# A change to a kernel

A Trainium2 kernel in Tile. Each change is traced through the code before it is run; then its result is given, and at the end why.

## The inputs

The reference program's inputs, by name, type and shape:

~~~text
L0_attn_a_x: float32 [2, 2048, 256]
L0_attn_a_gamma: float32 [256]
L0_attn_a_w_qkva: float32 [768, 256]
L0_attn_b_W_q: float32 [256, 1024]
L0_attn_b_W_k: float32 [256, 1024]
L0_attn_b_W_v: float32 [256, 1024]
L0_attn_b_W_o: float32 [1024, 256]
L0_ffn_W1: float32 [1024, 256]
L0_ffn_b1: float32 [1024]
L0_ffn_W2: float32 [256, 1024]
L0_ffn_b2: float32 [256]
~~~

## The kernel

This version passes the check below.

~~~python
from contextlib import ExitStack
import concourse.bass as bass
import concourse.tile as tile
from concourse import mybir
from concourse.masks import make_identity, make_upper_triangular
from concourse._compat import with_exitstack
FP = mybir.dt.float32
AF = mybir.ActivationFunctionType
ALU = mybir.AluOpType
AX = mybir.AxisListType
P = 128
B, T, D = 2, 2048, 256
ND = D // P
FF = 4 * D
NF = FF // P
H, DK = 16, 64
NPR = H * DK // P
NCH = B * T // P
CPB = T // P
BC = 4
BT = BC * P
NBLK = T // BT
CH = 64
HC = 2
HT = HC * P
LN_EPS = 1e-5
RMS_EPS = 1e-12
@with_exitstack
def kernel_body(
    ctx: ExitStack,
    tc: tile.TileContext,
    x: bass.AP,
    gamma: bass.AP,
    wqkva_t: bass.AP,
    w_q: bass.AP,
    w_k: bass.AP,
    w_v: bass.AP,
    w_o: bass.AP,
    w1_t: bass.AP,
    b1: bass.AP,
    w2_t: bass.AP,
    b2: bass.AP,
    out: bass.AP,
):
    nc = tc.nc
    xf = x.rearrange("b t d -> (b t) d")
    of = out.rearrange("b t d -> (b t) d")
    const = ctx.enter_context(tc.tile_pool(name="const", bufs=1))
    psum = ctx.enter_context(tc.tile_pool(name="psum", bufs=8, space=bass.MemoryType.PSUM))
    def bank(shape, name):
        return psum.tile(shape, FP, tag="ps", name=name)
    x_sb = const.tile([P, NCH, D], FP, name="x_sb")
    wqkva = const.tile([P, ND, 3 * D], FP, name="wqkva")
    gam = const.tile([P, ND], FP, name="gam")
    b1_sb = const.tile([P, NF], FP, name="b1_sb")
    b2_sb = const.tile([P, D], FP, name="b2_sb")
    w1 = const.tile([P, ND, FF], FP, name="w1")
    w2 = const.tile([P, NF, D], FP, name="w2")
    wq = const.tile([P, ND, H * DK], FP, name="wq")
    wk = const.tile([P, ND, H * DK], FP, name="wk")
    wv = const.tile([P, ND, H * DK], FP, name="wv")
    wo = const.tile([P, NPR, D], FP, name="wo")
    blocks = [b * CPB + k * BC for k in range(NBLK) for b in range(B)]
    def rows(ap, g0, n):
        return ap[g0 * P : (g0 + n) * P, :].rearrange("(c p) d -> p c d", p=P)
    for g0 in blocks:
        nc.sync.dma_start(out=x_sb[:, g0 : g0 + BC, :], in_=rows(xf, g0, BC))
    nc.gpsimd.dma_start(out=wqkva, in_=wqkva_t.rearrange("(c p) e -> p c e", p=P))
    nc.gpsimd.dma_start(out=gam, in_=gamma)
    nc.gpsimd.dma_start(out=w1, in_=w1_t.rearrange("(c p) e -> p c e", p=P))
    nc.gpsimd.dma_start(out=w2, in_=w2_t.rearrange("(c p) e -> p c e", p=P))
    nc.gpsimd.dma_start(out=b1_sb, in_=b1)
    nc.gpsimd.dma_start(out=b2_sb, in_=b2.partition_broadcast(P))
    for w_sb, w_in in ((wq, w_q), (wk, w_k), (wv, w_v), (wo, w_o)):
        nc.gpsimd.dma_start(out=w_sb, in_=w_in.rearrange("(c p) e -> p c e", p=P))
    ident = const.tile([P, P], FP, name="ident")
    make_identity(nc, ident)
    mask = const.tile([P, P], FP, name="mask")
    make_upper_triangular(nc, mask, val=1.0, diag=False)
    nc.gpsimd.affine_select(
        out=mask, in_=mask, compare_op=ALU.not_equal, fill=1.0, base=0,
        pattern=[[-1, P]], channel_multiplier=1,
    )
    mask2 = const.tile([P, CH], FP, name="mask2")
    for c in range(2):
        r = slice(c * CH, (c + 1) * CH)
        nc.gpsimd.tensor_copy(mask2[r, :], mask[r, r])
    ones = const.tile([P, P], FP, name="ones")
    nc.vector.memset(ones, 1.0)
    mhalf = const.tile([P, BC], FP, name="mhalf")
    nc.gpsimd.memset(mhalf, -0.5)
    def normed(pool, g0, n, rms=False):
        st = pool.tile([P, n, 6], FP, tag="st", name=f"st{g0}")
        mv = pool.tile([P, n, 2], FP, tag="mv", name=f"mv{g0}")
        rs = pool.tile([P, n], FP, tag="rs", name=f"rs{g0}")
        for c in range(n):
            nc.vector.bn_stats(st[:, c, :], x_sb[:, g0 + c, :])
            nc.vector.bn_aggr(mv[:, c, :], st[:, c, :])
        var = mv[:, :, 1]
        nc.gpsimd.tensor_scalar_add(rs, var, LN_EPS)
        nc.gpsimd.tensor_tensor(rs, rs, mhalf[:, :n], ALU.pow)
        if rms:
            ss = pool.tile([P, n], FP, tag="ss", name=f"ss{g0}")
            nc.gpsimd.tensor_tensor(ss, var, rs, ALU.mult)
            nc.gpsimd.tensor_tensor(ss, ss, rs, ALU.mult)
            nc.gpsimd.tensor_scalar(ss, ss, float(D), RMS_EPS * RMS_EPS, ALU.mult, ALU.max)
            nc.gpsimd.tensor_tensor(ss, ss, mhalf[:, :n], ALU.pow)
            nc.gpsimd.tensor_scalar_mul(ss, ss, float(D) ** 0.5)
            nc.gpsimd.tensor_tensor(rs, rs, ss, ALU.mult)
        xn = pool.tile([P, n, D], FP, tag="xn", name=f"xn{g0}")
        for c in range(n):
            nc.vector.tensor_scalar(
                xn[:, c, :], x_sb[:, g0 + c, :], mv[:, c, 0:1], rs[:, c : c + 1],
                ALU.subtract, ALU.mult,
            )
        xnT = pool.tile([P, ND, n * P], FP, tag="xnT", name=f"xnT{g0}")
        for d in range(ND):
            pt = bank([P, n * P], f"pt{g0}_{d}")
            for c in range(n):
                nc.tensor.transpose(
                    pt[:, c * P : (c + 1) * P], xn[:, c, d * P : (d + 1) * P], ident
                )
            if rms:
                nc.scalar.activation(xnT[:, d, :], pt, AF.Copy, scale=gam[:, d : d + 1])
            else:
                nc.scalar.copy(xnT[:, d, :], pt)
        return xnT
    def ternary(pool, w, name):
        wf = w.rearrange("p c e -> p (c e)")
        n = wf.shape[1]
        part = pool.tile([P, n // 64], FP, tag="part", name=f"part_{name}")
        nc.vector.tensor_reduce(
            part, wf.rearrange("p (a e) -> p a e", e=64), AX.X, ALU.add, apply_absolute_value=True
        )
        tot = pool.tile([P, 1], FP, tag="tot", name=f"tot_{name}")
        nc.vector.tensor_reduce(tot, part, AX.X, ALU.add)
        pm = bank([P, 1], f"pm_{name}")
        nc.tensor.matmul(pm, lhsT=ones, rhs=tot, start=True, stop=True)
        hs = pool.tile([P, 1], FP, tag="hs", name=f"hs_{name}")
        nc.vector.tensor_scalar(hs, pm, 1.0 / (P * n), 1e-8, ALU.mult, ALU.max)
        nc.vector.tensor_scalar_mul(hs, hs, 0.5)
        nhs = pool.tile([P, 1], FP, tag="nhs", name=f"nhs_{name}")
        nc.vector.tensor_scalar_mul(nhs, hs, -1.0)
        t = pool.tile([P, n], FP, tag="t", name=f"t_{name}")
        nc.vector.tensor_scalar(t, wf, hs, None, ALU.is_gt)
        nc.vector.scalar_tensor_tensor(t, wf, nhs, t, ALU.is_lt, ALU.subtract)
        nc.vector.tensor_tensor(t, wf, t, ALU.add)
        nc.vector.tensor_tensor(wf, wf, t, ALU.subtract)
    def scan_block(pool, g0, last):
        xnT = normed(pool, g0, BC, rms=True)
        for e in range(ND):
            ps = []
            for part in (2, 1, 0):
                pq = bank([P, BT], f"pq{g0}_{e}_{part}")
                col = part * D + e * P
                for d in range(ND):
                    nc.tensor.matmul(
                        pq, lhsT=wqkva[:, d, col : col + P], rhs=xnT[:, d, :],
                        start=(d == 0), stop=(d == ND - 1),
                    )
                ps.append(pq)
            pa, pkv, pq = ps
            a = pool.tile([P, BT], FP, tag="a", name=f"a{g0}_{e}")
            nc.scalar.activation(a, pa, AF.Sigmoid)
            sc = pool.tile([P, BT], FP, tag="sc", bufs=6, name=f"sc{g0}_{e}")
            before = last.get(e)
            nc.vector.tensor_tensor_scan(
                sc, a, pkv, 0.0 if before is None else before[:, BT - 1 : BT], ALU.mult, ALU.add
            )
            last[e] = sc
            y = pool.tile([P, BT], FP, tag="y", name=f"y{g0}_{e}")
            nc.vector.tensor_tensor(y, sc, pq, ALU.mult)
            py = bank([P, BC, P], f"py{g0}_{e}")
            for c in range(BC):
                nc.tensor.transpose(py[:, c, :], y[:, c * P : (c + 1) * P], ident)
            xs = x_sb[:, g0 : g0 + BC, e * P : (e + 1) * P]
            nc.vector.tensor_tensor(xs, xs, py, ALU.add)
    def ffn_block(pool, g0, store):
        xnT = normed(pool, g0, BC)
        hT = pool.tile([P, NF, BT], FP, tag="hT", name=f"hT{g0}")
        for f in range(NF):
            ph = bank([P, BT], f"ph{g0}_{f}")
            for d in range(ND):
                nc.tensor.matmul(
                    ph, lhsT=w1[:, d, f * P : (f + 1) * P], rhs=xnT[:, d, :],
                    start=(d == 0), stop=(d == ND - 1),
                )
            nc.scalar.activation(hT[:, f, :], ph, AF.Gelu, bias=b1_sb[:, f : f + 1])
        for c in range(0, BC, 2):
            po = bank([P, 2, D], f"po{g0}_{c}")
            for j in range(2):
                for f in range(NF):
                    nc.tensor.matmul(
                        po[:, j, :], lhsT=hT[:, f, (c + j) * P : (c + j + 1) * P], rhs=w2[:, f, :],
                        start=(f == 0), stop=(f == NF - 1),
                    )
            ob = pool.tile([P, 2, D], FP, tag="ob", name=f"ob{g0}_{c}")
            nc.vector.tensor_tensor(
                ob, po, b2_sb.unsqueeze(1).to_broadcast([P, 2, D]), ALU.add
            )
            xs = x_sb[:, g0 + c : g0 + c + 2, :]
            nc.gpsimd.tensor_tensor(xs, xs, ob, ALU.add)
        if store:
            nc.sync.dma_start(out=rows(of, g0, BC), in_=x_sb[:, g0 : g0 + BC, :])
    def attention(pool, state):
        halves = [slice(0, CH), slice(CH, P)]
        def feats(h, p):
            return slice(p * P + h * DK, p * P + (h + 1) * DK)
        steps = [(b, n) for n in range(CPB) for b in range(B)]
        d = [dict() for _ in steps]
        before = {}
        cur = {}
        def norm(s):
            b, n = steps[s]
            if n % HC == 0:
                cur[b] = normed(pool, b * CPB + n, HC)
            d[s]["xnT"] = cur[b]
            d[s]["o"] = (n % HC) * P
        def project_q(s):
            b, n = steps[s]
            if n % HC == 0:
                xnT = d[s]["xnT"]
                qT = pool.tile([P, NPR, HT], FP, tag="qT", bufs=2, name=f"qT{b}_{n}")
                for p0 in range(0, NPR, 2):
                    pq = bank([P, 2, HT], f"hq{b}_{n}_{p0}")
                    for j in range(2):
                        for e in range(ND):
                            nc.tensor.matmul(
                                pq[:, j, :], lhsT=wq[:, e, (p0 + j) * P : (p0 + j + 1) * P],
                                rhs=xnT[:, e, :], start=(e == 0), stop=(e == ND - 1),
                            )
                    nc.scalar.copy(qT[:, p0 : p0 + 2, :], pq)
                cur[b, "q"] = qT
            o = d[s]["o"]
            d[s]["qT"] = cur[b, "q"][:, :, o : o + P]
        def project(s, w, nm):
            b, n = steps[s]
            o = d[s]["o"]
            t = pool.tile([P, H * DK], FP, tag=nm, name=f"{nm}{b}_{n}")
            for h in range(2):
                pk = bank([P, 512], f"h{nm}{b}_{n}_{h}")
                for e in range(ND):
                    nc.tensor.matmul(
                        pk, lhsT=d[s]["xnT"][:, e, o : o + P], rhs=w[:, e, h * 512 : (h + 1) * 512],
                        start=(e == 0), stop=(e == ND - 1),
                    )
                nc.scalar.copy(t[:, h * 512 : (h + 1) * 512], pk)
            d[s][nm] = t
        def turned(src, s, nm):
            b, n = steps[s]
            t = pool.tile([P, NPR, P], FP, tag=nm, name=f"{nm}{b}_{n}")
            for g in range(2):
                pt = bank([P, 4, P], f"h{nm}{b}_{n}_{g}")
                for j in range(4):
                    nc.tensor.transpose(pt[:, j, :], src(4 * g + j), ident)
                nc.vector.tensor_copy(t[:, 4 * g : 4 * g + 4, :], pt)
            d[s][nm] = t
        mask8 = mask2.unsqueeze(1).to_broadcast([P, NPR, CH])
        def products(s, left, nm):
            b, n = steps[s]
            banks = [bank([P, NPR, CH], f"h{nm}{b}_{n}_{h}") for h in range(2)]
            for p in range(NPR):
                for c in range(2):
                    for h in range(2):
                        nc.tensor.matmul(
                            banks[h][halves[c], p, :], lhsT=d[s][left][halves[h], p, halves[c]],
                            rhs=d[s]["qT"][halves[h], p, halves[c]], start=True, stop=True,
                        )
            d[s][nm] = []
            for h in range(2):
                pm = pool.tile([P, NPR, CH], FP, tag=f"{nm}{h}", name=f"{nm}{b}_{n}_{h}")
                nc.vector.tensor_tensor(pm, banks[h], mask8, ALU.mult)
                d[s][nm].append(pm)
        def inter(s, sums, nm):
            b, n = steps[s]
            banks = [bank([P, NPR, CH], f"h{nm}{b}_{n}_{c}") for c in range(2)]
            for c in range(2):
                if d[s][sums][c] is None:
                    continue
                for p in range(NPR):
                    for h in range(2):
                        nc.tensor.matmul(
                            banks[c][halves[h], p, :], lhsT=d[s][sums][c][halves[h], p, :],
                            rhs=d[s]["qT"][halves[h], p, halves[c]],
                            start=(p == 0), stop=False, skip_group_check=True,
                        )
            d[s][nm + "b"] = banks
        def intra(s, sums, nat, pm, nm):
            b, n = steps[s]
            banks = d[s][nm + "b"]
            for p in range(NPR):
                for c in range(2):
                    for h in range(2):
                        nc.tensor.matmul(
                            banks[c][halves[h], p, :], lhsT=d[s][nat][halves[c], feats(h, p)],
                            rhs=d[s][pm][h][halves[c], p, :],
                            start=(d[s][sums][c] is None and p == 0), stop=True,
                            skip_group_check=True,
                        )
            t = pool.tile([P, NPR, P], FP, tag=nm, name=f"{nm}{b}_{n}")
            for c in range(2):
                nc.scalar.copy(t[:, :, halves[c]], banks[c])
            d[s][nm] = t
        def update(s, left, right, sums):
            b, n = steps[s]
            prev = before.get((b, sums))
            last = n == CPB - 1
            banks = [bank([P, NPR, DK], f"h{sums}{b}_{n}_{c}") for c in range(1 if last else 2)]
            for p in range(NPR):
                for c in range(len(banks)):
                    for h in range(2):
                        nc.tensor.matmul(
                            banks[c][halves[h], p, :], lhsT=d[s][left][halves[c], feats(h, p)],
                            rhs=d[s][right][halves[c], feats(h, p)], start=True, stop=True,
                        )
            d[s][sums] = [prev]
            for c in range(len(banks)):
                t = state.tile([P, NPR, DK], FP, tag=f"{sums}{b}", bufs=3, name=f"{sums}{b}_{n}_{c}")
                if prev is None:
                    nc.vector.tensor_copy(t, banks[c])
                else:
                    nc.vector.tensor_tensor(t, prev, banks[c], ALU.add)
                d[s][sums].append(t)
                prev = t
            before[b, sums] = prev
        def outward(s):
            b, n = steps[s]
            py = bank([P, D], f"hy{b}_{n}")
            for p in range(NPR):
                nc.tensor.matmul(
                    py, lhsT=d[s]["oT"][:, p, :], rhs=wo[:, p, :],
                    start=(p == 0), stop=(p == NPR - 1),
                )
            xs = x_sb[:, b * CPB + n, :]
            nc.vector.tensor_tensor(xs, xs, py, ALU.add)
        def keys(s):
            kN = d[s]["kN"]
            turned(lambda p: kN[:, p * P : (p + 1) * P], s, "kT")
        norm(0)
        norm(1)
        project(0, wk, "kN")
        project_q(0)
        project(0, wv, "vN")
        keys(0)
        update(0, "kN", "kN", "S")
        for s in range(len(steps) + 1):
            here, past, ahead = s < len(steps), s > 0, s + 1 < len(steps)
            if past:
                uN = d[s - 1]["uN"].rearrange("p a e -> p (a e)")
                d[s - 1]["uN"] = uN
                update(s - 1, "uN", "vN", "M")
            if here:
                inter(s, "S", "uT")
                products(s, "kT", "p1")
            if past:
                inter(s - 1, "M", "oT")
                products(s - 1, "uT", "p2")
            if s + 2 < len(steps):
                norm(s + 2)
            if ahead:
                project(s + 1, wk, "kN")
                project_q(s + 1)
            if here:
                intra(s, "S", "kN", "p1", "uT")
            if past:
                intra(s - 1, "M", "vN", "p2", "oT")
            if ahead:
                update(s + 1, "kN", "kN", "S")
            if ahead:
                project(s + 1, wv, "vN")
                keys(s + 1)
            if here:
                uT = d[s]["uT"]
                turned(lambda p: uT[:, p, :], s, "uN")
            if past:
                outward(s - 1)
                d[s - 1].clear()
    with tc.tile_pool(name="scan", bufs=2) as scan_pool, tc.tile_pool(name="ffn1", bufs=2) as ffn_pool:
        last = [{} for _ in range(B)]
        with tc.tile_pool(name="tern", bufs=2) as tern_pool:
            for i, g0 in enumerate(blocks):
                scan_block(scan_pool, g0, last[g0 // CPB])
                if i == 0:
                    ternary(tern_pool, w1, "w1")
                if i == 1:
                    ternary(tern_pool, w2, "w2")
        for g0 in blocks:
            ffn_block(ffn_pool, g0, store=False)
    with tc.tile_pool(name="attn", bufs=2) as attn_pool, tc.tile_pool(name="state", bufs=1) as state_pool:
        with tc.manual_schedule(engines={mybir.EngineType.PE}):
            attention(attn_pool, state_pool)
    with tc.tile_pool(name="ffn2", bufs=2) as ffn_pool:
        for g0 in blocks:
            ffn_block(ffn_pool, g0, store=True)
def kernel(**inputs):
    import numpy as _np
    import concourse.bacc as _bacc
    import concourse.tile as _tile
    from concourse import mybir as _mybir
    from concourse.bass_utils import run_bass_kernel_spmd as _run
    def given(name):
        return _np.asarray(inputs[name])
    laid_out = {
        "x": given("L0_attn_a_x"),
        "gamma": given("L0_attn_a_gamma").reshape(ND, P).T,
        "wqkva_t": given("L0_attn_a_w_qkva").T,
        "w_q": given("L0_attn_b_W_q"),
        "w_k": given("L0_attn_b_W_k"),
        "w_v": given("L0_attn_b_W_v"),
        "w_o": given("L0_attn_b_W_o"),
        "w1_t": given("L0_ffn_W1").T,
        "b1": given("L0_ffn_b1").reshape(NF, P).T,
        "w2_t": given("L0_ffn_W2").T,
        "b2": given("L0_ffn_b2"),
    }
    nc = _bacc.Bacc("TRN2", target_bir_lowering=False, num_devices=1)
    arrays, args = {}, []
    for name, a in laid_out.items():
        a = _np.ascontiguousarray(a)
        arrays[f"in_{name}_dram"] = a
        args.append(nc.dram_tensor(f"in_{name}_dram", a.shape, _mybir.dt.from_np(a.dtype), kind="ExternalInput").ap())
    out = nc.dram_tensor("out_0_dram", (B, T, D), _mybir.dt.float32, kind="ExternalOutput").ap()
    with _tile.TileContext(nc) as tc:
        kernel_body(tc, *args, out)
    r = _run(nc, [arrays], core_ids=[0])
    return r.results[0]["out_0_dram"]
~~~

## The check

Each version is built for the chip and then run in the instruction-level simulator with its race detector on. The run must end, and the outputs must be finite and agree with the reference within bounds. A version can fail by a data race, a semaphore race, a deadlock, NaN or inf, wrong values, a read of memory that it has not written, or a refusal by the build. The simulator fills memory that was never written with NaN and refuses most reads of bytes that still belong to an earlier tile. Tile gives a tile its slot at its first write; tiles of one tag take their slots in the order in which the code first writes them, while other ready work may be reordered; a deadlock over slots is found when the kernel is built. The race detector takes semaphore waits and drains, with what follows from them, as order. Queue order serves between TensorE's matmuls and transposes, except in the row-tile case below; on another engine it does not order a compute instruction's write after an earlier compute instruction's read, whatever the distance. It also counts as data races, when nothing orders them, two engines on one PSUM bank and 32-partition quadrant, reads included; two matmuls from different row tiles of one tiling mode into one bank and quadrant; and two Pool instructions in which different Q7 cores both read or both write the same 16 partitions, the cores being counted from each operand's start partition. A wait on an engine's compute instruction covers its earlier compute instructions. Most reads of SBUF or PSUM bytes last written under another tensor's name are refused, padding included.

## Change 1, to the kernel above

~~~diff
--- before.py
+++ after.py
@@ -1,4 +1,4 @@
-from contextlib import ExitStack
+from contextlib import ExitStack, contextmanager
 import concourse.bass as bass
 import concourse.tile as tile
 from concourse import mybir
@@ -22,7 +22,6 @@
 NBLK = T // BT
 CH = 64
 HC = 2
-HT = HC * P
 LN_EPS = 1e-5
 RMS_EPS = 1e-12
 @with_exitstack
@@ -46,9 +45,16 @@
     xf = x.rearrange("b t d -> (b t) d")
     of = out.rearrange("b t d -> (b t) d")
     const = ctx.enter_context(tc.tile_pool(name="const", bufs=1))
-    psum = ctx.enter_context(tc.tile_pool(name="psum", bufs=8, space=bass.MemoryType.PSUM))
-    def bank(shape, name):
-        return psum.tile(shape, FP, tag="ps", name=name)
+    banks_of = {}
+    def bank(shape, name, tag="ps"):
+        pool, bufs = banks_of[tag]
+        return pool.tile(shape, FP, tag=tag, bufs=bufs, name=name)
+    @contextmanager
+    def psum(name, **tags):
+        with tc.tile_pool(name=name, bufs=1, space=bass.MemoryType.PSUM) as pool:
+            banks_of.clear()
+            banks_of.update({tag: (pool, n) for tag, n in tags.items()})
+            yield
     x_sb = const.tile([P, NCH, D], FP, name="x_sb")
     wqkva = const.tile([P, ND, 3 * D], FP, name="wqkva")
     gam = const.tile([P, ND], FP, name="gam")
@@ -175,8 +181,9 @@
                 nc.tensor.transpose(py[:, c, :], y[:, c * P : (c + 1) * P], ident)
             xs = x_sb[:, g0 : g0 + BC, e * P : (e + 1) * P]
             nc.vector.tensor_tensor(xs, xs, py, ALU.add)
-    def ffn_block(pool, g0, store):
-        xnT = normed(pool, g0, BC)
+    def ffn_block(pool, g0, store, xnT=None):
+        if xnT is None:
+            xnT = normed(pool, g0, BC)
         hT = pool.tile([P, NF, BT], FP, tag="hT", name=f"hT{g0}")
         for f in range(NF):
             ph = bank([P, BT], f"ph{g0}_{f}")
@@ -202,7 +209,7 @@
             nc.gpsimd.tensor_tensor(xs, xs, ob, ALU.add)
         if store:
             nc.sync.dma_start(out=rows(of, g0, BC), in_=x_sb[:, g0 : g0 + BC, :])
-    def attention(pool, state):
+    def attention(pool, state, then):
         halves = [slice(0, CH), slice(CH, P)]
         def feats(h, p):
             return slice(p * P + h * DK, p * P + (h + 1) * DK)
@@ -214,34 +221,29 @@
             b, n = steps[s]
             if n % HC == 0:
                 cur[b] = normed(pool, b * CPB + n, HC)
-            d[s]["xnT"] = cur[b]
-            d[s]["o"] = (n % HC) * P
+            o = (n % HC) * P
+            d[s]["xnT"] = cur[b][:, :, o : o + P]
         def project_q(s):
             b, n = steps[s]
-            if n % HC == 0:
-                xnT = d[s]["xnT"]
-                qT = pool.tile([P, NPR, HT], FP, tag="qT", bufs=2, name=f"qT{b}_{n}")
-                for p0 in range(0, NPR, 2):
-                    pq = bank([P, 2, HT], f"hq{b}_{n}_{p0}")
-                    for j in range(2):
-                        for e in range(ND):
-                            nc.tensor.matmul(
-                                pq[:, j, :], lhsT=wq[:, e, (p0 + j) * P : (p0 + j + 1) * P],
-                                rhs=xnT[:, e, :], start=(e == 0), stop=(e == ND - 1),
-                            )
-                    nc.scalar.copy(qT[:, p0 : p0 + 2, :], pq)
-                cur[b, "q"] = qT
-            o = d[s]["o"]
-            d[s]["qT"] = cur[b, "q"][:, :, o : o + P]
+            t = pool.tile([P, NPR, P], FP, tag="qT", bufs=2, name=f"qT{b}_{n}")
+            for g in range(2):
+                pq = bank([P, 4, P], f"hq{b}_{n}_{g}")
+                for j in range(4):
+                    for e in range(ND):
+                        nc.tensor.matmul(
+                            pq[:, j, :], lhsT=wq[:, e, (4 * g + j) * P : (4 * g + j + 1) * P],
+                            rhs=d[s]["xnT"][:, e, :], start=(e == 0), stop=(e == ND - 1),
+                        )
+                nc.scalar.copy(t[:, 4 * g : 4 * g + 4, :], pq)
+            d[s]["qT"] = t
         def project(s, w, nm):
             b, n = steps[s]
-            o = d[s]["o"]
-            t = pool.tile([P, H * DK], FP, tag=nm, name=f"{nm}{b}_{n}")
+            t = pool.tile([P, H * DK], FP, tag=nm, bufs=2, name=f"{nm}{b}_{n}")
             for h in range(2):
                 pk = bank([P, 512], f"h{nm}{b}_{n}_{h}")
                 for e in range(ND):
                     nc.tensor.matmul(
-                        pk, lhsT=d[s]["xnT"][:, e, o : o + P], rhs=w[:, e, h * 512 : (h + 1) * 512],
+                        pk, lhsT=d[s]["xnT"][:, e, :], rhs=w[:, e, h * 512 : (h + 1) * 512],
                         start=(e == 0), stop=(e == ND - 1),
                     )
                 nc.scalar.copy(t[:, h * 512 : (h + 1) * 512], pk)
@@ -273,14 +275,14 @@
                 d[s][nm].append(pm)
         def inter(s, sums, nm):
             b, n = steps[s]
-            banks = [bank([P, NPR, CH], f"h{nm}{b}_{n}_{c}") for c in range(2)]
-            for c in range(2):
-                if d[s][sums][c] is None:
-                    continue
-                for p in range(NPR):
+            banks = [bank([P, NPR, CH], f"h{nm}{b}_{n}_{c}", nm) for c in range(2)]
+            for p in range(NPR):
+                for c in range(2):
+                    if d[s][sums][c] is None:
+                        continue
                     for h in range(2):
                         nc.tensor.matmul(
-                            banks[c][halves[h], p, :], lhsT=d[s][sums][c][halves[h], p, :],
+                            banks[c][halves[h ^ c], p, :], lhsT=d[s][sums][c][halves[h], p, :],
                             rhs=d[s]["qT"][halves[h], p, halves[c]],
                             start=(p == 0), stop=False, skip_group_check=True,
                         )
@@ -292,14 +294,15 @@
                 for c in range(2):
                     for h in range(2):
                         nc.tensor.matmul(
-                            banks[c][halves[h], p, :], lhsT=d[s][nat][halves[c], feats(h, p)],
+                            banks[c][halves[h ^ c], p, :], lhsT=d[s][nat][halves[c], feats(h, p)],
                             rhs=d[s][pm][h][halves[c], p, :],
                             start=(d[s][sums][c] is None and p == 0), stop=True,
                             skip_group_check=True,
                         )
             t = pool.tile([P, NPR, P], FP, tag=nm, name=f"{nm}{b}_{n}")
-            for c in range(2):
-                nc.scalar.copy(t[:, :, halves[c]], banks[c])
+            nc.scalar.copy(t[:, :, halves[0]], banks[0])
+            for h in range(2):
+                nc.scalar.copy(t[halves[h], :, halves[1]], banks[1][halves[h ^ 1], :, :])
             d[s][nm] = t
         def update(s, left, right, sums):
             b, n = steps[s]
@@ -340,42 +343,49 @@
         norm(1)
         project(0, wk, "kN")
         project_q(0)
+        keys(0)
         project(0, wv, "vN")
-        keys(0)
         update(0, "kN", "kN", "S")
         for s in range(len(steps) + 1):
             here, past, ahead = s < len(steps), s > 0, s + 1 < len(steps)
-            if past:
-                uN = d[s - 1]["uN"].rearrange("p a e -> p (a e)")
-                d[s - 1]["uN"] = uN
-                update(s - 1, "uN", "vN", "M")
             if here:
                 inter(s, "S", "uT")
                 products(s, "kT", "p1")
-            if past:
-                inter(s - 1, "M", "oT")
-                products(s - 1, "uT", "p2")
-            if s + 2 < len(steps):
-                norm(s + 2)
             if ahead:
                 project(s + 1, wk, "kN")
-                project_q(s + 1)
             if here:
                 intra(s, "S", "kN", "p1", "uT")
             if past:
                 intra(s - 1, "M", "vN", "p2", "oT")
             if ahead:
-                update(s + 1, "kN", "kN", "S")
-            if ahead:
                 project(s + 1, wv, "vN")
-                keys(s + 1)
             if here:
                 uT = d[s]["uT"]
                 turned(lambda p: uT[:, p, :], s, "uN")
+                d[s]["uN"] = d[s]["uN"].rearrange("p a e -> p (a e)")
+            if ahead:
+                update(s + 1, "kN", "kN", "S")
+            if here:
+                update(s, "uN", "vN", "M")
+            if s + 2 < len(steps):
+                norm(s + 2)
+            if s + 1 == len(steps):
+                then()
+            if ahead:
+                project_q(s + 1)
+            if here:
+                inter(s, "M", "oT")
+                products(s, "uT", "p2")
+            if ahead:
+                keys(s + 1)
             if past:
                 outward(s - 1)
                 d[s - 1].clear()
-    with tc.tile_pool(name="scan", bufs=2) as scan_pool, tc.tile_pool(name="ffn1", bufs=2) as ffn_pool:
+    with (
+        psum("psum1", ps=8),
+        tc.tile_pool(name="scan", bufs=2) as scan_pool,
+        tc.tile_pool(name="ffn1", bufs=2) as ffn_pool,
+    ):
         last = [{} for _ in range(B)]
         with tc.tile_pool(name="tern", bufs=2) as tern_pool:
             for i, g0 in enumerate(blocks):
@@ -386,12 +396,20 @@
                     ternary(tern_pool, w2, "w2")
         for g0 in blocks:
             ffn_block(ffn_pool, g0, store=False)
-    with tc.tile_pool(name="attn", bufs=2) as attn_pool, tc.tile_pool(name="state", bufs=1) as state_pool:
-        with tc.manual_schedule(engines={mybir.EngineType.PE}):
-            attention(attn_pool, state_pool)
-    with tc.tile_pool(name="ffn2", bufs=2) as ffn_pool:
-        for g0 in blocks:
-            ffn_block(ffn_pool, g0, store=True)
+    with tc.tile_pool(name="norm2", bufs=1) as norm_pool:
+        ready = []
+        def then():
+            ready.append(normed(norm_pool, blocks[0], BC))
+        with (
+            psum("psum2", ps=4, uT=2, oT=2),
+            tc.tile_pool(name="attn", bufs=1) as attn_pool,
+            tc.tile_pool(name="state", bufs=1) as state_pool,
+            tc.manual_schedule(engines={mybir.EngineType.PE}),
+        ):
+            attention(attn_pool, state_pool, then)
+        with psum("psum3", ps=8), tc.tile_pool(name="ffn2", bufs=2) as ffn_pool:
+            for i, g0 in enumerate(blocks):
+                ffn_block(ffn_pool, g0, store=True, xnT=ready[0] if i == 0 else None)
 def kernel(**inputs):
     import numpy as _np
     import concourse.bacc as _bacc
~~~

### Trace

1. The diff, hunk by hunk.
 - Import of `contextmanager`; `HT` is dropped.
 - `bank` gets a tag and looks it up in `banks_of`; `psum(...)` opens one PSUM pool per phase.
 - `ffn_block` may take a ready `xnT`.
 - `attention` gets `then`.
 - `norm` stores a 128-column slice of `cur[b]` instead of the tile and an offset.
 - `project_q` runs each step into a [P, 8, 128] tile, tag `qT`, `bufs=2`.
 - `project` gets `bufs=2`.
 - `inter` takes banks of tag `uT` or `oT`, runs p outermost, and writes `halves[h ^ c]`.
 - `intra` writes `halves[h ^ c]` and uses three copies to undo the swap.
 - The loop body is reordered.
 - Phases: psum1 with ps=8; psum2 with ps=4, uT=2, oT=2; psum3 with ps=8. The pool `attn` goes from `bufs=2` to `bufs=1`, and `norm2` is new with `bufs=1`.

2. PSUM count. Phases 1 and 3 use 8 banks. Phase 2 uses 4 + 2 + 2 = 8. Each tile is at most 512 fp32, one bank: [P,4,P] is 512 and [P,NPR,CH] is 512. This fits the 8 banks.

3. Does the half swap keep the values? For c=1, `inter` and `intra` both put head h into half h^1 of bank 1. The copies write `t[halves[h], :, halves[1]]` from `banks[1][halves[h ^ 1], :, :]`, so head h returns to half h. Bank 0 has h^0 = h and is copied whole. The values hold. The ScalarE copy reads partitions 64 on and writes from 0, or the reverse. The Trainium skill does not say that input and output must share a start partition, and start partitions 0 and 64 are quadrant starts.

4. Do row tiles meet in one bank and quadrant? In `inter`, half k of bank c is written by row tile k^c only. In `intra`, bank c is written by row tile c. Bank 0 half 1 therefore sees row tile 1, then row tile 0. Between them, `products(s, "kT", "p1")` follows `inter` on TensorE, VectorE's mask multiply waits for those matmuls, and `intra` reads its result through `rhs=d[s][pm][h][halves[c], p, :]`. That wait covers the earlier `inter` matmuls. The oT pair has the same chain through p2, one iteration later.

5. Start flags. With p outermost in `inter`, p=0 starts each (c, h), a separate bank and pair of quadrants. Later p write other columns with cleared bits and overwrite, and `intra` then adds. For n=0, c=0 the sum is None, so `inter` skips that bank and `intra` starts it at p=0. Each `first_mm` clears only the 64 partitions written, so the other half's partial sums survive.

6. Bank tags over time. uT(s) banks are taken in `inter(s, "S", "uT")` and freed by the copies in `intra(s)` in the same iteration. oT(s) banks are taken late in iteration s and freed in iteration s+1 by `intra(s, ...)`, ahead of the next `inter` with oT. The four ps banks serve short groups whose readers run on VectorE and ScalarE. These tags form no cycle by themselves.

7. Pool `attn` now defaults to one slot per tag. Tags without their own `bufs`: st, mv, rs, xn, xnT, kT, uN, uT, oT, p10, p11, p20, p21.
 - kT(s) is last read by `products(s, "kT", "p1")`; kT(s+1) is written at the end of iteration s. One slot is enough.
 - uT(s) is last read by `products(s, "uT", "p2")` in iteration s; the next is written in s+1.
 - p2(s) is read in iteration s+1 before the next p2 is written.
 - uN(s) is read by `update(s, "uN", "vN", "M")` directly after.
 - oT(s-1) is read by `outward(s - 1)` in the iteration that writes it.

8. What of xnT, also one slot? `normed` is untouched and allocates `pool.tile([P, ND, n * P], FP, tag="xnT", ...)` with no `bufs`. The steps are (0,0), (1,0), (0,1), (1,1), ... `norm(0)` has b=0, n=0, so it makes tile X0 for chunks n=0 and 1 of batch 0. `norm(1)` has b=1, n=0, so it makes tile X1, another tile of the same tag.

9. Who last reads X0? `norm(2)` in iteration 0 has b=0, n=1, and 1 % 2 is nonzero, so no new tile is made; `d[2]["xnT"]` is `cur[0][:, :, 128:256]`, a slice of X0. Its readers are `project(2, wk, "kN")`, `project(2, wv, "vN")` and `project_q(2)`, all in iteration 1. X0's slot is freed only after them.

10. Who needs X1? Its first write is `nc.scalar.copy(xnT[:, d, :], pt)` inside `norm(1)`, and that must wait for X0's slot. Its first reader is `project(1, wk, "kN")` in iteration 0. TensorE is under `manual_schedule`, so its order is that of the code: `project(1)` comes before `project(2)`. The chain is: X1's copy waits for X0's release, the release waits for `project(2)` on TensorE, that stands behind `project(1)`, and `project(1)` waits for X1's copy. This is a cycle.

11. Could another order break it? The copy is on ScalarE and may be moved, yet it still needs the slot. If X1 took the slot first, tag order would be broken, and `project(0)` would need X0 before it. The earlier `bufs=2` gave X0 and X1 separate slots; a third tile, made by `norm(4)` in iteration 2, came after X0's last readers.

12. Remaining places.
 - vN with two slots: vN(s-1) is read by `intra(s-1, ...)` just before vN(s+1) is written.
 - qT with two: qT(s+1) is written while qT(s) is live and qT(s-1) is done.
 - State tags with three: previous, first and second; the next pair comes after the `inter` that read the old ones.
 - `then()` runs once, at s=31, after `norm` has ended; its xnT sits in `norm2`, which stays open for the final FFN. Batch 0's chunks 0 to 3 got their last `outward` long before.
 - SBUF: constants are about 89 KiB, attention and state under 80 KiB, norm2 about 8 KiB; there is room below 208 KiB.

13. Weighing. The half swap, the flags, the bank split and the reordering hold. The one-slot xnT tag, with two batches interleaved and each tile living over two steps, gives a cycle that does not depend on timing. It is met when the schedule is made, before any simulated instruction. The forecast is a deadlock over slots, found at build.

Verdict before the run: it deadlocks (chance of passing: 3 in 100).

### Result

The version deadlocked.

~~~text
DeadlockException: Deadlock detected!
Tile xnT16_1674 (needed by I-1678, InstTensorCopy from kernel.py::132) is waiting for a slot of tag 'xnT' of pool 'attn' (bufs=1); all of that tag's slots are held by xnT0_1653.
Tile xn18_3045 (needed by I-3046, InstTensorScalarPtr from kernel.py::118) is waiting for a slot of tag 'xn' of pool 'attn' (bufs=1); all of that tag's slots are held by xn2_2657.
Tile mv4_4159 (needed by I-4162, InstBNStatsAggregate from kernel.py::104) is waiting for a slot of tag 'mv' of pool 'attn' (bufs=1); all of that tag's slots are held by mv18_3037.
Tile st20_4546 (needed by I-4549, InstBNStats from kernel.py::103) is waiting for a slot of tag 'st' of pool 'attn' (bufs=1); all of that tag's slots are held by st4_4158.
If the tiles on a line above must be live at the same time, raise bufs= for their tag or give some of them another tag.
  line 441, in kernel: with _tile.TileContext(nc) as tc:
~~~

## Trying a fix

Steps 8 to 10 found it: the first line has xnT16 (the trace's X1) waiting for the one 'xnT' slot of 'attn', held by xnT0 (X0). The xn18, mv4 and st20 lines are later norms queued behind. The tag needs two slots.

~~~diff
--- before.py
+++ after.py
@@ -120,5 +120,5 @@
                 ALU.subtract, ALU.mult,
             )
-        xnT = pool.tile([P, ND, n * P], FP, tag="xnT", name=f"xnT{g0}")
+        xnT = pool.tile([P, ND, n * P], FP, tag="xnT", bufs=2, name=f"xnT{g0}")
         for d in range(ND):
             pt = bank([P, n * P], f"pt{g0}_{d}")
~~~

xnT0 and xnT16 get separate slots. The third tile comes from norm(4) in iteration 2, after project_q(2) in iteration 1 last read xnT0; norm(5) likewise follows project_q(3). The other one-slot tags end before their next write. Attention grows by 2 KiB per partition and norm2 by 4 KiB, well inside the space. The remaining risk is a fault in the new PSUM order or half swap that the deadlock hid. Chance of passing: 88 in 100.

The patched version passed the check.

The run confirms that two `xnT` slots end the deadlock and that no second fault was hidden behind it; the patched version was not run on a chip. The patch cures the fault, adds no order, and keeps the change's PSUM split, half swap and loop order. It gives up only space, including a second `xnT` slot in `norm2`, which `then()` does not use.

## Why change 1 failed

The rule is that tiles of one tag which must be live together need as many slots. It follows because a tile holds its slot until its last use is done. Here X0 and X1 had to be live together: X0 is first written before X1, as tiles of one tag are in code order, and TensorE, held to code order by `manual_schedule`, reaches X1's first reader before X0's last one. Before the change the default `bufs=2` of the pool `attn` protected the untouched line in `normed`, with the same two batches interleaved and the same two-chunk tiles.

On a chip. The build stops while the instructions are being ordered, so no program exists and nothing reaches a chip.

The trace in hindsight. The forecast was right, and by the right cause. Steps 8 to 10 decided it, and they hold.

Step 7 has one false phrase: uN(s) "is read by `update(s, "uN", "vN", "M")` directly after". While `ahead` holds, `update(s + 1, "kN", "kN", "S")` stands between. One slot is still enough there: the patched version leaves `uN` with one and passes.

Step 3 named no rule that allows the ScalarE copies to start at partition 0 on one side and 64 on the other. The patched version keeps those copies and passed, so the check accepts them.

To carry over. When a pool's default `bufs` is lowered, list every tag that inherits it, including those in helpers the diff does not touch, and count the tiles of each tag that are live together. With interleaved batches, tiles that serve several steps and one engine held to code order, look for a tile whose later reader stands behind the first reader of the next tile.
